# A change to a kernel

A Trainium2 kernel in Tile for eight cores. Each change is traced through the code before it is run; then its result is given, and at the end why.

## The inputs

From the reference program:

~~~python
kernel_name = 'mk_seq_preln_d1_jaxref_r4_aba6a8'
~~~

The reference program's inputs, by name, type and shape, before any split over the cores:

~~~text
L0_attn_x: bfloat16 [8, 1024, 256]
L0_attn_gamma: bfloat16 [256]
L0_attn_Wq: bfloat16 [256, 1024]
L0_attn_Wkv: bfloat16 [256, 2048]
L0_attn_W_bilinear: bfloat16 [16, 64, 64]
L0_attn_Wo: bfloat16 [1024, 256]
L0_ffn_ln1_g: bfloat16 [256]
L0_ffn_ln1_b: bfloat16 [256]
L0_ffn_w1: bfloat16 [1024, 256]
L0_ffn_b1: bfloat16 [1024]
L0_ffn_ln2_g: bfloat16 [1024]
L0_ffn_ln2_b: bfloat16 [1024]
L0_ffn_w2: bfloat16 [256, 1024]
L0_ffn_b2: bfloat16 [256]
~~~

## The kernel

This version passes the check below.

~~~python
import numpy as np
import concourse.bass as bass
import concourse.tile as tile
from concourse import mybir
FP32 = mybir.dt.float32
FP16 = mybir.dt.float16
BF16 = mybir.dt.bfloat16
ACT = mybir.ActivationFunctionType
ALU = mybir.AluOpType
AX = mybir.AxisListType
N = 1024
DIM = 256
NT = 8
NP = 8
EPS = 1e-5
def input_shard_spec():
    return {"L0_attn_x": (("core_a", "core_b", "hbm"), None, None)}
def _tables():
    d = 64
    theta = (1.0 / np.float32(10000.0) ** (np.arange(0, d, 2, dtype=np.float32) / np.float32(d))).astype(np.float32)
    fr = np.arange(N, dtype=np.float32)[:, None] * theta[None, :]
    emb = np.concatenate([fr, fr], axis=-1).astype(np.float32)
    c, s = np.cos(emb).T, np.sin(emb).T
    idx = np.arange(64)
    sgn = np.where(idx % 2 == 0, -1.0, 1.0)[:, None]
    cos2 = np.concatenate([c, c], 0)
    sin_signed = np.concatenate([s * sgn] * 2, 0)
    sin_partner = np.concatenate([s[idx ^ 1] * -sgn] * 2, 0)
    perm = (np.arange(128)[None, :] * 8 + np.arange(8)[:, None]).reshape(-1)
    tab = np.stack([cos2, sin_signed, sin_partner], 1)[:, :, perm].astype(np.float16)
    return tab
def kernel(tc, ins, outs):
    nc = tc.nc
    I = {k[3:]: v[tuple(slice(None) for _ in v.shape)] for k, v in ins.items()}
    out = outs[0]
    tab_np = _tables()
    tab_d = nc.inline_tensor(tab_np, name="rope_tab")
    eye_d = nc.inline_tensor(np.eye(128, dtype=np.float16), name="eye16")
    from contextlib import ExitStack
    with ExitStack() as st:
        cp = st.enter_context(tc.sbuf_pool(name="const", bufs=1))
        wp = st.enter_context(tc.sbuf_pool(name="work", bufs=2))
        dp = st.enter_context(tc.tile_pool(name="dram", bufs=1, space=bass.MemoryType.DRAM))
        psS = st.enter_context(tc.psum_pool(name="psS", bufs=3))
        psM = st.enter_context(tc.psum_pool(name="psM", bufs=2))
        evacs = []
        def late(f, *a, **k):
            evacs.append(lambda: f(*a, **k))
        def flush():
            for f in evacs:
                f()
            evacs.clear()
        qlive = set()
        held = [0]
        used = [0]
        def mtile(shape, dt=FP32):
            return psM.tile(shape, dt, name="m", tag="m")
        ET = mybir.EngineType
        st.enter_context(tc.manual_schedule(engines={ET.PE, ET.DVE, ET.Activation, ET.Pool, ET.SP}))
        x_sb = cp.tile([128, NT, DIM], BF16, name="x_sb")
        xv = I["attn_x"][0].rearrange("(p t) d -> p t d", p=128)
        wq = cp.tile([128, 2, 1024], BF16, name="wq")
        wkv = cp.tile([128, 2, 2048], BF16, name="wkv")
        wkv_v = I["attn_Wkv"].rearrange("(c p) n -> p c n", p=128)
        ident = cp.tile([128, 128], FP16, name="ident")
        identb = cp.tile([128, 128], BF16, name="identb")
        vecs = cp.tile([128, 6, 2], BF16, name="vecs")
        tab = cp.tile([128, 3, 1024], FP16, name="tab")
        bd = cp.tile([128, NP, 128], BF16, name="bd")
        bdp = cp.tile([128, NP, 128], BF16, name="bdp")
        wo = cp.tile([128, 8, DIM], BF16, name="wo")
        b1f = cp.tile([128, 8], FP32, name="b1f")
        hv = cp.tile([128, 3, 8], BF16, name="hv")
        b2bc = cp.tile([128, DIM], BF16, name="b2bc")
        wt = wp.tile([128, 2, 8, DIM], BF16, name="g", tag="g", bufs=1)
        wz = wp.tile([128, 2, 8, DIM], BF16, name="gq", tag="gq", bufs=1)
        w1t = wt[:, 0].rearrange("p a b -> p (a b)")
        w2t = wt[:, 1].rearrange("p a b -> p (a b)")
        neg = wz[:, 0].rearrange("p a b -> p (a b)")
        nc.sync.dma_start(out=x_sb[:, 0:4], in_=xv[:, 0:4])
        nc.scalar.dma_start(out=x_sb[:, 4:8], in_=xv[:, 4:8])
        nc.gpsimd.dma_start(out=ident[:], in_=eye_d[:, :])
        nc.vector.memset(bd[:], 0.0)
        nc.vector.memset(bdp[:], 0.0)
        nc.gpsimd.dma_start(out=vecs[:, 0, :], in_=I["attn_gamma"].rearrange("(c p) -> p c", p=128), allow_slow_non_contiguous=True)
        nc.sync.dma_start(out=wkv[:, :, 0:1024], in_=wkv_v[:, :, 0:1024])
        nc.scalar.dma_start(out=wq[:], in_=I["attn_Wq"].rearrange("(c p) n -> p c n", p=128))
        nc.sync.dma_start(out=tab[:], in_=tab_d[:, :, :])
        W = I["attn_W_bilinear"]
        for par in range(2):
            o = 64 * par
            wv_ = W[par::2].rearrange("q d e -> d q e")
            (nc.sync if par else nc.scalar).dma_start(out=bd[o:o + 64, :, o:o + 64], in_=wv_)
            (nc.sync if par else nc.scalar).dma_start(out=bdp[o:o + 64:2, :, o:o + 64], in_=wv_[1::2])
            (nc.sync if par else nc.scalar).dma_start(out=bdp[o + 1:o + 64:2, :, o:o + 64], in_=wv_[0::2])
        def late_loads():
            nc.sync.dma_start_transpose(out=w1t.rearrange("p (a b) -> p a b", a=2), in_=I["ffn_w1"])
            nc.sync.dma_start_transpose(out=wt[:, 1], in_=I["ffn_w2"])
        def late_loads2():
            nc.gpsimd.dma_start(out=wkv[:, :, 1024:2048], in_=wkv_v[:, :, 1024:2048])
            nc.gpsimd.dma_start(out=hv[:, 1, :], in_=I["ffn_ln2_g"].rearrange("(c p) -> p c", p=128), allow_slow_non_contiguous=True)
            nc.gpsimd.dma_start(out=hv[:, 2, :], in_=I["ffn_ln2_b"].rearrange("(c p) -> p c", p=128), allow_slow_non_contiguous=True)
            nc.gpsimd.dma_start(out=vecs[:, 1, :], in_=I["ffn_ln1_g"].rearrange("(c p) -> p c", p=128), allow_slow_non_contiguous=True)
            nc.gpsimd.dma_start(out=vecs[:, 2, :], in_=I["ffn_ln1_b"].rearrange("(c p) -> p c", p=128), allow_slow_non_contiguous=True)
            nc.gpsimd.dma_start(out=hv[:, 0, :], in_=I["ffn_b1"].rearrange("(c p) -> p c", p=128), allow_slow_non_contiguous=True)
            nc.gpsimd.dma_start(out=b2bc[:], in_=I["ffn_b2"].partition_broadcast(128))
            nc.gpsimd.dma_start(out=wo[:], in_=I["attn_Wo"].rearrange("(c p) n -> p c n", p=128))
        st6 = cp.tile([128, NT, 6], FP32, name="st6")
        mv = cp.tile([128, NT, 2], FP32, name="mv")
        rr = cp.tile([128, NT], FP32, name="rr")
        xnT = cp.tile([128, 2, N], FP16, name="xnT")
        xh = cp.tile([128, NT, DIM], FP16, name="xh")
        gam = cp.tile([128, 2], FP32, name="gam")
        nc.gpsimd.tensor_copy(out=identb[:], in_=ident[:])
        mhalf = cp.tile([128, NT], FP32, name="mhalf")
        nc.gpsimd.memset(mhalf[:], -0.5)
        nc.gpsimd.tensor_copy(out=gam[:], in_=vecs[:, 0, :])
        def double_rstd(r, var, n):
            nc.gpsimd.tensor_scalar(out=r, in0=var, scalar1=1.0 + EPS, scalar2=EPS * EPS, op0=ALU.mult, op1=ALU.add)
            nc.gpsimd.tensor_tensor(out=r, in0=r, in1=mhalf[:, 0:n], op=ALU.pow)
        for h in range(2):
            for t in range(4 * h, 4 * h + 4):
                nc.vector.bn_stats(out=st6[:, t, :], in_=x_sb[:, t, :])
                nc.vector.bn_aggr(out=mv[:, t, :], in_=st6[:, t, :])
            double_rstd(rr[:, 4 * h:4 * h + 4], mv[:, 4 * h:4 * h + 4, 1], 4)
        for h in range(2):
            for t in range(4 * h, 4 * h + 4):
                nc.vector.tensor_scalar(out=xh[:, t, :], in0=x_sb[:, t, :], scalar1=mv[:, t, 0:1],
                                        scalar2=rr[:, t:t + 1], op0=ALU.subtract, op1=ALU.mult)
            for c in range(2):
                pt = mtile([128, 512], FP16)
                for i in range(4):
                    t = 4 * h + i
                    nc.tensor.transpose(out=pt[:, i * 128:(i + 1) * 128], in_=xh[:, t, c * 128:(c + 1) * 128], identity=ident[:])
                if c == 0:
                    nc.vector.tensor_scalar(out=xnT[:, c, h * 512:(h + 1) * 512], in0=pt[:], scalar1=gam[:, c:c + 1], scalar2=None, op0=ALU.mult)
                else:
                    nc.scalar.activation(out=xnT[:, c, h * 512:(h + 1) * 512], in_=pt[:], func=ACT.Copy, scale=gam[:, c:c + 1])
        kt = cp.tile([128, NP, N], FP16, name="kt")
        va = cp.tile([128, NT, 16, 65], FP16, name="va")
        qt = cp.tile([128, NP, 512], FP16, name="qt")
        nc.gpsimd.memset(va[:, :, :, 64:65], 1.0)
        def g_k(p):
            kraw = wp.tile([128, N], FP16, name="kraw")
            for j in range(2):
                while held[0] or used[0]:
                    yield
                ps = mtile([128, 512])
                used[0] = 1
                for c in range(2):
                    nc.tensor.matmul(ps[:], wkv[:, c, p * 128:(p + 1) * 128], xnT[:, c, j * 512:(j + 1) * 512], start=c == 0, stop=c == 1)
                late(nc.scalar.copy, out=kraw[:, j * 512:(j + 1) * 512], in_=ps[:])
                yield
            kc = wp.tile([128, N], FP16, name="kc")
            ks = wp.tile([128, N], FP16, name="ks")
            for j in range(2):
                s = slice(j * 512, (j + 1) * 512)
                e = nc.vector if p == 0 else nc.gpsimd
                e.tensor_tensor(out=kc[:, s], in0=kraw[:, s], in1=tab[:, 0, s], op=ALU.mult)
                e.tensor_tensor(out=ks[:, s], in0=kraw[:, s], in1=tab[:, 2, s], op=ALU.mult)
            yield
            yield
            yield
            for j in range(2):
                while held[0] or used[0]:
                    yield
                ps = mtile([128, 512])
                used[0] = 1
                nc.tensor.matmul(ps[:], bd[:, p, :], kc[:, j * 512:(j + 1) * 512], start=True, stop=False)
                nc.tensor.matmul(ps[:], bdp[:, p, :], ks[:, j * 512:(j + 1) * 512], start=False, stop=True)
                if j == 0 and p > 0:
                    late(nc.scalar.mul, out=kt[:, p, j * 512:(j + 1) * 512], in_=ps[:], mul=0.125)
                else:
                    late(nc.vector.tensor_scalar, out=kt[:, p, j * 512:(j + 1) * 512], in0=ps[:], scalar1=0.125, scalar2=None, op0=ALU.mult)
                yield
        def g_v(p):
            for tb in range(2):
                while held[0] or used[0]:
                    yield
                ps = mtile([128, 4, 128])
                used[0] = 1
                for i in range(4):
                    t = tb * 4 + i
                    for c in range(2):
                        nc.tensor.matmul(ps[:, i, :], xnT[:, c, t * 128:(t + 1) * 128],
                                         wkv[:, c, 1024 + p * 128:1024 + (p + 1) * 128], start=c == 0, stop=c == 1)
                late(nc.scalar.copy, out=va[:, tb * 4:(tb + 1) * 4, 2 * p:2 * p + 2, 0:64],
                     in_=ps[:].rearrange("p i (h d) -> p i h d", h=2))
                yield
        def g_q(p, half):
            o = half * 512
            while held[0] or used[0] or len(qlive) >= 3:
                yield
            qlive.add((p, half))
            ps = mtile([128, 512])
            used[0] = 1
            for c in range(2):
                nc.tensor.matmul(ps[:], wq[:, c, p * 128:(p + 1) * 128], xnT[:, c, o:o + 512], start=c == 0, stop=c == 1)
            qraw = wp.tile([128, 512], FP16, name="qraw", bufs=3)
            late(nc.scalar.copy, out=qraw[:], in_=ps[:])
            yield
            qsw = wp.tile([128, 512], FP16, name="qsw", bufs=3)
            nc.sync.dma_start(out=qsw[0:128:2, :], in_=qraw[1:128:2, :])
            nc.sync.dma_start(out=qsw[1:128:2, :], in_=qraw[0:128:2, :])
            qa = wp.tile([128, 512], FP16, name="qa", bufs=3)
            eq = nc.vector if (p, half) == (0, 0) else nc.gpsimd
            eq.tensor_tensor(out=qa[:], in0=qraw[:], in1=tab[:, 0, o:o + 512], op=ALU.mult)
            yield
            yield
            yield
            yield
            yield
            qb = wp.tile([128, 512], FP16, name="qb")
            eq.tensor_tensor(out=qb[:], in0=qsw[:], in1=tab[:, 1, o:o + 512], op=ALU.mult)
            qlive.discard((p, half))
            eq.tensor_tensor(out=qt[:, p, :], in0=qa[:], in1=qb[:], op=ALU.add)
            yield
        w1q = cp.tile([128, 2, 1024], BF16, name="w1q")
        gp = cp.tile([128, 8, 256], FP16, name="gp")
        g1s = cp.tile([128, 2, 2], FP32, name="g1s")
        dbc = cp.tile([128, DIM], FP32, name="dbc")
        sc = cp.tile([128, 8], FP32, name="sc")
        ones_bf = cp.tile([128, 1], BF16, name="ones_bf")
        ones16c = cp.tile([128, 1], FP16, name="ones16c")
        onesf = wp.tile([128, 256], FP32, name="onesf", tag="x1")
        ones16 = cp.tile([128, 128], FP16, name="ones16")
        ab = cp.tile([128, 2], FP32, name="ab")
        mn = cp.tile([128, 2], FP32, name="mn")
        g2f = cp.tile([128, 8, 1], FP32, name="g2f")
        def g_prep():
            nc.gpsimd.memset(ones_bf[:], 1.0 / 1024)
            nc.gpsimd.memset(ones16c[:], 1.0 / 1024)
            nc.gpsimd.memset(onesf[:], 1.0)
            nc.gpsimd.memset(ones16[:], 1.0 / 1024)
            nc.gpsimd.tensor_copy(out=b1f[:], in_=hv[:, 0, :])
            nc.gpsimd.tensor_copy(out=g2f[:, :, 0], in_=hv[:, 1, :])
            bb = wp.tile([128, 8, 128], BF16, name="bb", tag="aT")
            nc.gpsimd.tensor_copy(out=bb[:], in_=hv[:, 2, :].unsqueeze(2).to_broadcast([128, 8, 128]))
            while held[0] or used[0]:
                yield
            pm = mtile([128, 2])
            used[0] = 1
            held[0] = 1
            nc.tensor.matmul(pm[:], onesf[:, 0:128], ab[:], start=True, stop=True)
            yield
            nc.vector.tensor_scalar(out=mn[:], in0=pm[:], scalar1=1.0 / (1024 * 256), scalar2=EPS, op0=ALU.mult, op1=ALU.max)
            held[0] = 0
            nc.vector.reciprocal(out=sc[:, 0:2], in_=mn[:])
            nc.vector.reciprocal(out=sc[:, 2:4], in_=sc[:, 0:2])
            yield
            nc.gpsimd.tensor_scalar(out=sc[:, 4:5], in0=sc[:, 1:2], scalar1=sc[:, 1:2], scalar2=-1.0, op0=ALU.mult, op1=ALU.mult)
            nc.gpsimd.tensor_scalar(out=sc[:, 5:6], in0=sc[:, 4:5], scalar1=-EPS, scalar2=None, op0=ALU.mult)
            nc.gpsimd.tensor_scalar(out=g1s[:, 0, :], in0=vecs[:, 1, :], scalar1=sc[:, 2:3], scalar2=None, op0=ALU.mult)
            nc.gpsimd.tensor_scalar(out=g1s[:, 1, :], in0=vecs[:, 2, :], scalar1=sc[:, 2:3], scalar2=None, op0=ALU.mult)
            for src, dst, k in ((w2t, wz[:, 1].rearrange("p a b -> p (a b)"), 1),
                                (w1t, w1q[:].rearrange("p a b -> p (a b)"), 0)):
                nc.vector.tensor_scalar(out=neg, in0=src, scalar1=sc[:, k:k + 1], scalar2=-0.5, op0=ALU.mult, op1=ALU.is_lt)
                yield
                nc.vector.tensor_scalar(out=dst, in0=src, scalar1=sc[:, k:k + 1], scalar2=0.5, op0=ALU.mult, op1=ALU.is_gt)
                yield
                nc.vector.tensor_tensor(out=dst, in0=dst, in1=neg, op=ALU.subtract)
                yield
            w2q = wz[:, 1]
            g2 = xh
            for c in range(8):
                nc.vector.tensor_scalar(out=g2[:, c, :], in0=w2q[:, c, :], scalar1=g2f[:, c, :], scalar2=None, op0=ALU.mult)
                if c % 4 == 3:
                    yield
            yield
            while held[0] or used[0]:
                yield
            pc = mtile([128, DIM])
            used[0] = 1
            held[0] = 1
            for c in range(8):
                nc.tensor.matmul(pc[:], ones16[:], g2[:, c, :], start=c == 0, stop=c == 7)
            yield
            csum = wp.tile([128, DIM], FP16, name="csum", tag="qraw", bufs=3)
            nc.vector.tensor_copy(out=csum[:], in_=pc[:])
            held[0] = 0
            yield
            for c in range(8):
                nc.vector.tensor_tensor(out=gp[:, c, 0:DIM], in0=g2[:, c, :], in1=csum[:], op=ALU.subtract)
                if c % 2 == 1:
                    yield
            while held[0] or used[0]:
                yield
            pd = mtile([128, DIM])
            used[0] = 1
            held[0] = 1
            for c in range(8):
                nc.tensor.matmul(pd[:], bb[:, c, :], w2q[:, c, :], start=c == 0, stop=c == 7)
            yield
            nc.vector.scalar_tensor_tensor(out=dbc[:], in0=pd[:], scalar=sc[:, 3:4], in1=b2bc[:], op0=ALU.mult, op1=ALU.add)
            held[0] = 0
            yield
        SENDS = ((0, 4), (4, 6), (6, 7), (7, 8))
        every = [dp.tile([8, 128, t1 - t0, DIM], BF16, name=f"every{t0}") for t0, t1 in SENDS]
        obuf = cp.tile([128, NT, DIM], BF16, name="obuf")
        x1d = {}
        posted = set()
        out_ready = set()
        normed = set()
        def g_post(t, attn, hslot, hTt):
            aT = wp.tile([128, 8, 128], FP16, name="aT", tag="aT")
            nc.sync.dma_start_transpose(out=aT[:], in_=attn)
            yield
            yield
            yield
            yield
            while held[0] or used[0]:
                yield
            py = mtile([128, DIM])
            held[0] = 1
            used[0] = 1
            for c in range(8):
                nc.tensor.matmul(py[:], aT[:, c, :], wo[:, c, :], start=c == 0, stop=False)
            nc.tensor.matmul(py[:], identb[:], x_sb[:, t, :], start=False, stop=True)
            yield
            x1 = wp.tile([128, DIM], FP32, name="x1")
            late(nc.scalar.copy, out=x1[:], in_=py[:])
            held[0] = 0
            yield
            s6 = wp.tile([128, 6], FP32, name="s6")
            m2 = wp.tile([128, 2], FP32, name="m2")
            r2 = wp.tile([128, 2], FP32, name="r2")
            nc.vector.bn_stats(out=s6[:], in_=x1[:])
            nc.vector.bn_aggr(out=m2[:], in_=s6[:])
            double_rstd(r2[:, 0:1], m2[:, 1:2], 1)
            nc.gpsimd.tensor_scalar(out=r2[:, 1:2], in0=m2[:, 0:1], scalar1=r2[:, 0:1], scalar2=-1.0, op0=ALU.mult, op1=ALU.mult)
            yield
            xd = wp.tile([128, DIM], FP32, name="xd", bufs=5)
            nc.gpsimd.tensor_tensor(out=xd[:], in0=x1[:], in1=dbc[:], op=ALU.add)
            x1d[t] = xd
            yield
            xh1 = wp.tile([128, DIM], FP16, name="xh1")
            late(nc.scalar.activation, out=xh1[:], in_=x1[:], func=ACT.Identity, scale=r2[:, 0:1], bias=r2[:, 1:2])
            yield
            while held[0] or used[0]:
                yield
            pt = mtile([128, 2, 128], FP16)
            used[0] = 1
            for c in range(2):
                nc.tensor.transpose(out=pt[:, c, :], in_=xh1[:, c * 128:(c + 1) * 128], identity=ident[:])
            for c in range(2):
                o = hTt[:, c, hslot * 128:(hslot + 1) * 128]
                late(nc.scalar.activation, out=o, in_=pt[:, c, :], func=ACT.Identity,
                     scale=g1s[:, 0, c:c + 1], bias=g1s[:, 1, c:c + 1])
            posted.add(t)
            yield
        def up1(o, hTs, hc):
            for c in range(2):
                nc.tensor.matmul(o, w1q[:, c, hc * 128:(hc + 1) * 128], hTs[:, c], start=c == 0, stop=c == 1)
        bursts = []
        def g_ffn(tiles, hTt):
            n = 128 * len(tiles)
            while not posted.issuperset(tiles):
                yield
            g = wp.tile([128, 8, 512], FP16, name="g", tag="g", bufs=1)
            gq = wp.tile([128, 8, 512], BF16, name="gq", tag="gq", bufs=1)
            def burst():
                S = psS.tile([128, N], FP32, name="S", tag="S")
                for hc in range(8):
                    o = S[:, (hc % 2) * 512:(hc % 2) * 512 + n]
                    up1(o, hTt[:, :, 0:n], hc)
                    nc.scalar.activation(out=g[:, hc, 0:n], in_=o, func=ACT.Gelu, bias=b1f[:, hc:hc + 1])
                    nc.gpsimd.tensor_tensor(out=gq[:, hc, 0:n], in0=g[:, hc, 0:n], in1=g[:, hc, 0:n], op=ALU.mult)
            bursts.append(burst)
            for _ in range(3 + len(tiles)):
                yield
            for i, t in enumerate(tiles):
                s = slice(i * 128, (i + 1) * 128)
                while held[0] or used[0]:
                    yield
                pq = mtile([128, 2])
                held[0] = 1
                used[0] = 1
                for hc in range(8):
                    nc.tensor.matmul(pq[:, 0:1], g[:, hc, s], ones16c[:], start=hc == 0, stop=hc == 7)
                for hc in range(8):
                    nc.tensor.matmul(pq[:, 1:2], gq[:, hc, s], ones_bf[:], start=hc == 0, stop=hc == 7)
                yield
                q = wp.tile([128, 4], FP32, name="q4")
                nc.scalar.copy(out=q[:, 0:2], in_=pq[:])
                held[0] = 0
                nc.gpsimd.tensor_tensor(out=q[:, 2:3], in0=q[:, 0:1], in1=q[:, 0:1], op=ALU.mult)
                nc.gpsimd.tensor_tensor(out=q[:, 2:3], in0=q[:, 2:3], in1=q[:, 1:2], op=ALU.subtract)
                nc.gpsimd.tensor_scalar(out=q[:, 1:2], in0=q[:, 2:3], scalar1=sc[:, 4:5], scalar2=sc[:, 5:6], op0=ALU.mult, op1=ALU.add)
                nc.gpsimd.tensor_tensor(out=q[:, 3:4], in0=q[:, 1:2], in1=mhalf[:, 0:1], op=ALU.pow)
                while held[0] or used[0]:
                    yield
                po = mtile([128, 256])
                held[0] = 1
                used[0] = 1
                for hc in range(8):
                    nc.tensor.matmul(po[:], g[:, hc, s], gp[:, hc, :], start=hc == 0, stop=hc == 7)
                yield
                nc.vector.scalar_tensor_tensor(out=obuf[:, t, :], in0=po[:], scalar=q[:, 3:4], in1=x1d[t][:], op0=ALU.mult, op1=ALU.add)
                held[0] = 0
                out_ready.add(t)
                yield
        attA = cp.tile([128, 4, 1024], FP16, name="attA")
        attn = {t: cp.tile([128, 1024], FP16, name=f"attn{t}") for t in range(4, 6)}
        for t in range(4):
            attn[t] = attA[:, t]
        attn[6], attn[7] = attA[:, 0], attA[:, 1]
        hA = cp.tile([128, 2, 512], FP16, name="hA")
        hB = cp.tile([128, 2, 512], FP16, name="hB")
        units = [(p, t) for p in range(NP) for t in range(4)] + [(p, t) for t in range(4, 8) for p in range(NP)]
        LAG = 5
        starts = {}
        deadline = {}
        def at(slot, gen, due=None):
            starts.setdefault(slot, []).append(gen)
            deadline[gen] = slot if due is None else due
        gk = {p: g_k(p) for p in range(NP)}
        gq_ = {(p, h): g_q(p, h) for p in range(NP) for h in range(2)}
        gv = {p: g_v(p) for p in range(NP)}
        for p in range(NP):
            b = 8 * p
            at(max(b - 18, 0), gk[p], b - 4)
            at(max(b - 20, 0), gq_[p, 0], b - 6)
            at(max(b - 6, 0), gv[p], b + 6)
            at(36 + 4 * p, gq_[p, 1], 40 + 4 * p)
        at(10, g_prep(), 0)
        for i in range(4):
            at(2 * LAG + 4 * ((28 + i) // 2 + 1) + 1 + 2 * (i % 2), g_post(i, attn[i][:] if i >= 4 else attn[i], i, hA))
        at(86, g_ffn([0, 1, 2, 3], hA))
        for i in range(4, 6):
            at(2 * LAG + 4 * (4 * i + 4) + 1, g_post(i, attn[i][:], i - 4, hB))
        Pt, PTs, Ss, Os = {}, {}, {}, {}
        def finish(g):
            if g in active:
                active.remove(g)
            used[0] = 0
            flush()
            for _ in g:
                flush()
                used[0] = 0
            flush()
        def qk(s):
            p, t = units[s // 2]
            if s % 2 == 0:
                finish(gk[p])
                finish(gq_[p, t // 4])
            par, tl = s % 2, t % 4
            r = slice(64 * par, 64 * par + 64)
            S = psS.tile([128, N], FP32, name="S", tag="S")
            Ss[s] = S
            for j in range(2):
                nc.tensor.matmul(S[:, j * 512:(j + 1) * 512], qt[r, p, tl * 128:(tl + 1) * 128],
                                 kt[r, p, j * 512:(j + 1) * 512], start=True, stop=True)
        nms = {}
        def soft_max(s):
            nm = nms[s] = wp.tile([128, 1], FP32, name="nm", bufs=6)
            nc.vector.tensor_reduce(out=nm[:], in_=Ss[s][:], axis=AX.X, op=ALU.max, negate=True)
        def soft_exp(s):
            u, par = s // 2, s % 2
            if par == 0:
                Pt[u] = wp.tile([128, 2, N], FP16, name="P", tag="P", bufs=3)
            P, S = Pt[u], Ss.pop(s)
            nc.scalar.activation(out=P[:, par, :], in_=S[:], func=ACT.Exp, bias=nms.pop(s)[:, 0:1])
            if u == 63:
                if par == 0:
                    PTs[u] = wp.tile([128, 16, 128], FP16, name="PT", tag="PT", bufs=6)
                nc.sync.dma_start_transpose(out=PTs[u][:, 8 * par:8 * par + 8, :], in_=P[:, par, :])
            elif par == 1:
                PTs[u] = wp.tile([128, 16, 128], FP16, name="PT", tag="PT", bufs=6)
                nc.sync.dma_start_transpose(out=PTs[u][:], in_=P[:].rearrange("p a n -> p (a n)"))
        def pv(s):
            u, par = s // 2, s % 2
            p, t = units[u]
            if par == 0 and u % 2 == 0:
                Os[u // 2] = mtile([128, 2, 2, 65])
            PT, O = PTs[u], Os[u // 2]
            for c in range(8):
                nc.tensor.matmul(O[:, u % 2, par, :], PT[:, par * 8 + c, :], va[:, c, 2 * p + par, :], start=c == 0, stop=c == 7)
            if par == 1:
                PTs.pop(u)
        rcs = {}
        def norm_r(w):
            rcs[w] = wp.tile([128, 2, 2, 1], FP32, name="rc", bufs=3)
            nc.vector.reciprocal(out=rcs[w][:], in_=Os[w][:, :, :, 64:65])
        def norm_m(w):
            O = Os.pop(w)
            rc = rcs.pop(w)
            (p, t), (p2, t2) = units[2 * w], units[2 * w + 1]
            if t == t2:
                nc.vector.tensor_tensor(out=attn[t][:, p * 128:(p + 2) * 128].rearrange("p (a h d) -> p a h d", a=2, h=2),
                                        in0=O[:, :, :, 0:64], in1=rc[:].to_broadcast([128, 2, 2, 64]), op=ALU.mult)
            else:
                nc.vector.tensor_tensor(out=attA[:, t:t + 2, p * 128:(p + 1) * 128].rearrange("p a (h d) -> p a h d", h=2),
                                        in0=O[:, :, :, 0:64], in1=rc[:].to_broadcast([128, 2, 2, 64]), op=ALU.mult)
            for v in (2 * w, 2 * w + 1):
                normed.add(units[v])
        active = []
        k0, q0 = gk[0], gq_[0, 0]
        def step(g):
            used[0] = 0
            next(g)
            flush()
        step(q0)
        step(k0)
        step(k0)
        step(k0)
        step(q0)
        late_loads()
        late_loads2()
        step(k0)
        step(k0)
        step(k0)
        step(k0)
        junk = wz[:, 1].rearrange("p a b -> p (a b)")
        for _ in range(5):
            step(q0)
        for k in range(2):
            nc.scalar.activation(out=junk, in_=wt[:, k].rearrange("p a b -> p (a b)"), func=ACT.Abs, accum_out=ab[:, k:k + 1])
        finish(q0)
        finish(k0)
        qk(0)
        qk(1)
        for g, n in ((gq_[1, 0], 1), (gk[1], 3), (gq_[1, 0], 1)):
            for _ in range(n):
                step(g)
        active.extend((gq_[1, 0], gk[1]))
        def slot(s):
            used[0] = 0
            w = (s - 2 * LAG) // 4 - 1
            due = (s - 2 * LAG) % 4 == 0 and w >= 0
            soft_max(s)
            if due:
                norm_r(w)
                norm_m(w)
            if s + 2 < 128:
                qk(s + 2)
            if 0 <= s - 2 * LAG < 128:
                pv(s - 2 * LAG)
            active.extend(g for g in starts.pop(s, []) if g not in active)
            for g in sorted(active, key=lambda g: deadline.get(g, 0)):
                try:
                    next(g)
                except StopIteration:
                    active.remove(g)
            soft_exp(s)
            flush()
            while bursts:
                bursts.pop(0)()
        ov = out.rearrange("b (p t) d -> b p t d", p=128)
        is0 = nc.sync.partition_id() == 0
        groups = [list(range(8))]
        def send(cc, sem, k):
            t0, t1 = SENDS[k]
            e = every[k]
            inc = cc.remote_dma_broadcast_einops(e[:].rearrange("r p t d -> r p (t d)"), obuf[:, t0:t1, :].rearrange("p t d -> p (t d)"),
                                                 remote_sem=sem, repeat="R p f -> S R p f")
            cc.wait_inc(sem, inc, acquire=[e[:]])
        def store(k, r=slice(0, 8)):
            t0, t1 = SENDS[k]
            nc.sync.dma_start(out=ov[r, :, t0:t1, :], in_=every[k][r], cond=is0)
        storesA = list(range(8))
        def g_storeA():
            while storesA:
                r = storesA.pop()
                store(0, slice(r, r + 1))
                yield
                yield
        ffn45 = g_ffn([4, 5], hB)
        for s in range(128):
            if s >= 112 and ffn45 is not None and posted.issuperset((4, 5)):
                with tc.collective(replica_groups=groups, shared_outs=[every[0][:]], sems=1) as cc:
                    send(cc, cc.sems[0], 0)
                active.append(ffn45)
                ffn45 = None
                gst = g_storeA()
                at(s + 4, gst)
            slot(s)
        assert ffn45 is None and not starts
        active.remove(gst)
        for g in list(active):
            finish(g)
        for r in storesA:
            store(0, slice(r, r + 1))
        def post_ln(t, py):
            x1 = wp.tile([128, DIM], FP32, name="x1")
            nc.vector.tensor_tensor(out=x1[:], in0=py, in1=x_sb[:, t, :], op=ALU.add)
            s6 = wp.tile([128, 6], FP32, name="s6")
            m2 = wp.tile([128, 2], FP32, name="m2")
            r2 = wp.tile([128, 1], FP32, name="r2")
            nc.vector.bn_stats(out=s6[:], in_=x1[:])
            nc.vector.bn_aggr(out=m2[:], in_=s6[:])
            double_rstd(r2[:], m2[:, 1:2], 1)
            return x1, m2, r2
        def post_xh(t, x1, m2, r2):
            xh1 = wp.tile([128, DIM], FP16, name="xh1")
            nc.vector.tensor_scalar(out=xh1[:], in0=x1[:], scalar1=m2[:, 0:1], scalar2=r2[:], op0=ALU.subtract, op1=ALU.mult)
            pt = mtile([128, 2, 128], FP16)
            for c in range(2):
                nc.tensor.transpose(out=pt[:, c, :], in_=xh1[:, c * 128:(c + 1) * 128], identity=ident[:])
            o = hB[:, :, (t - 4) * 128:(t - 3) * 128]
            nc.vector.tensor_scalar(out=o[:, 0], in0=pt[:, 0, :], scalar1=g1s[:, 0, 0:1], scalar2=g1s[:, 1, 0:1], op0=ALU.mult, op1=ALU.add)
            nc.scalar.activation(out=o[:, 1], in_=pt[:, 1, :], func=ACT.Identity, scale=g1s[:, 0, 1:2], bias=g1s[:, 1, 1:2])
        def post_xd(t, x1):
            xd = wp.tile([128, DIM], FP32, name="xd", bufs=5)
            nc.vector.tensor_tensor(out=xd[:], in0=x1[:], in1=dbc[:], op=ALU.add)
            x1d[t] = xd
        gt = wp.tile([128, 8, 512], FP16, name="g", tag="g", bufs=1)
        gqt = wp.tile([128, 8, 512], BF16, name="gq", tag="gq", bufs=1)
        def ffn_up(t):
            i = t - 6
            gs = slice(i * 128, (i + 1) * 128)
            S = psS.tile([128, N], FP32, name="S", tag="S")
            for hc in range(8):
                o = S[:, (hc % 2) * 512 + (hc // 2) * 128:(hc % 2) * 512 + (hc // 2 + 1) * 128]
                up1(o, hB[:, :, (t - 4) * 128:(t - 3) * 128], hc)
                nc.scalar.activation(out=gt[:, hc, gs], in_=o, func=ACT.Gelu, bias=b1f[:, hc:hc + 1])
            for h in range(2):
                nc.vector.tensor_tensor(out=gqt[:, 4 * h:4 * h + 4, gs], in0=gt[:, 4 * h:4 * h + 4, gs], in1=gt[:, 4 * h:4 * h + 4, gs], op=ALU.mult)
        def ffn_down(t):
            i = t - 6
            gs = slice(i * 128, (i + 1) * 128)
            W = psS.tile([128, N], FP32, name="S", tag="S")
            pq, po = W[:, 0:2], W[:, 512:768]
            for hc in range(8):
                nc.tensor.matmul(pq[:, 0:1], gt[:, hc, gs], ones16c[:], start=hc == 0, stop=hc == 7)
            for hc in range(8):
                nc.tensor.matmul(pq[:, 1:2], gqt[:, hc, gs], ones_bf[:], start=hc == 0, stop=hc == 7)
            for hc in range(8):
                nc.tensor.matmul(po, gt[:, hc, gs], gp[:, hc, :], start=hc == 0, stop=hc == 7)
            return pq, po
        def ffn_scale(pq):
            q = wp.tile([128, 4], FP32, name="q4")
            nc.vector.tensor_copy(out=q[:, 0:2], in_=pq)
            nc.vector.scalar_tensor_tensor(out=q[:, 2:3], in0=q[:, 0:1], scalar=q[:, 0:1], in1=q[:, 1:2], op0=ALU.mult, op1=ALU.subtract)
            nc.vector.tensor_scalar(out=q[:, 1:2], in0=q[:, 2:3], scalar1=sc[:, 4:5], scalar2=sc[:, 5:6], op0=ALU.mult, op1=ALU.add)
            nc.gpsimd.tensor_tensor(out=q[:, 3:4], in0=q[:, 1:2], in1=mhalf[:, 0:1], op=ALU.pow)
            return q
        def ffn_out(t, po, q):
            nc.vector.scalar_tensor_tensor(out=obuf[:, t, :], in0=po, scalar=q[:, 3:4], in1=x1d[t][:], op0=ALU.mult, op1=ALU.add)
        aT6 = wp.tile([128, 8, 128], FP16, name="aT", tag="aT")
        nc.scalar.activation(out=sc[:, 6:7], in_=sc[:, 0:1], func=ACT.Gelu)
        def norm(w):
            norm_r(w)
            norm_m(w)
        for v in range(128 - 2 * LAG, 126):
            w = (v // 2) // 2
            if v % 4 == 0 and v > 128 - 2 * LAG and w - 1 in Os:
                norm(w - 1)
            pv(v)
            if v == 121:
                pt6 = psS.tile([128, N], FP32, name="S", tag="S")[:, 0:512].bitcast(FP16).rearrange("p (c n) -> p c n", c=8)
                for c in range(8):
                    nc.tensor.transpose(out=pt6[:, c, :], in_=attn[6][:, c * 128:(c + 1) * 128], identity=ident[:])
                nc.scalar.copy(out=aT6[:], in_=pt6)
            if v == 123:
                py6 = psS.tile([128, N], FP32, name="S", tag="S")[:, 0:DIM]
                for c in range(8):
                    nc.tensor.matmul(py6, aT6[:, c, :], wo[:, c, :], start=c == 0, stop=c == 7)
                ln6 = post_ln(6, py6)
        aT7 = wp.tile([128, 8, 128], FP16, name="aT", tag="aT")
        pt7 = mtile([128, 8, 128], FP16)
        for c in range(6):
            nc.tensor.transpose(out=pt7[:, c, :], in_=attn[7][:, c * 128:(c + 1) * 128], identity=ident[:])
        nc.scalar.copy(out=aT7[:, 0:6, :], in_=pt7[:, 0:6, :])
        pv(126)
        pv(127)
        norm(31)
        py7 = psS.tile([128, N], FP32, name="S", tag="S")[:, 0:DIM]
        for c in range(6):
            nc.tensor.matmul(py7, aT7[:, c, :], wo[:, c, :], start=c == 0, stop=False)
        pt8 = mtile([128, 2, 128], FP16)
        for c in range(2):
            nc.tensor.transpose(out=pt8[:, c, :], in_=attn[7][:, 768 + c * 128:896 + c * 128], identity=ident[:])
        nc.vector.tensor_copy(out=aT7[:, 6:8, :], in_=pt8[:])
        post_xh(6, *ln6)
        for c in range(6, 8):
            nc.tensor.matmul(py7, aT7[:, c, :], wo[:, c, :], start=False, stop=c == 7)
        ln7 = post_ln(7, py7)
        ffn_up(6)
        post_xd(6, ln6[0])
        cc_ctx = tc.collective(replica_groups=groups, shared_outs=[e[:] for e in every[1:]], sems=3)
        with cc_ctx as cc:
            send(cc, cc.sems[0], 1)
            store(1)
            pq6, po6 = ffn_down(6)
            q6 = ffn_scale(pq6)
            post_xh(7, *ln7)
            post_xd(7, ln7[0])
            ffn_out(6, po6, q6)
            send(cc, cc.sems[1], 2)
            store(2)
            ffn_up(7)
            pq7, po7 = ffn_down(7)
            q7 = ffn_scale(pq7)
            ffn_out(7, po7, q7)
            send(cc, cc.sems[2], 3)
            store(3)
~~~

## The check

Each version is built for the chip and then run in the instruction-level simulator with its race detector on. The run must end, and the outputs must be finite and agree with the reference within bounds. A version can fail by a data race, a semaphore race, a deadlock, NaN or inf, wrong values, a read of memory that it has not written, or a refusal by the build. The simulator fills memory that was never written with NaN and refuses most reads of bytes that still belong to an earlier tile. Tile gives a tile its slot at its first write; tiles of one tag take their slots in the order in which the code first writes them, while other ready work may be reordered; a deadlock over slots is found when the kernel is built. The race detector takes semaphore waits and drains, with what follows from them, as order. Queue order serves between TensorE's matmuls and transposes, except in the row-tile case below; on another engine it does not order a compute instruction's write after an earlier compute instruction's read, whatever the distance. It also counts as data races, when nothing orders them, two engines on one PSUM bank and 32-partition quadrant, reads included; two matmuls from different row tiles of one tiling mode into one bank and quadrant; and two Pool instructions in which different Q7 cores both read or both write the same 16 partitions, the cores being counted from each operand's start partition. A wait on an engine's compute instruction covers its earlier compute instructions. Most reads of SBUF or PSUM bytes last written under another tensor's name are refused, padding included.

## Change 1, to the kernel above

~~~diff
--- before.py
+++ after.py
@@ -346,8 +346,8 @@
                 o = hTt[:, c, hslot * 128:(hslot + 1) * 128]
                 late(nc.scalar.activation, out=o, in_=pt[:, c, :], func=ACT.Identity,
                      scale=g1s[:, 0, c:c + 1], bias=g1s[:, 1, c:c + 1])
+            yield
             posted.add(t)
-            yield
         def up1(o, hTs, hc):
             for c in range(2):
                 nc.tensor.matmul(o, w1q[:, c, hc * 128:(hc + 1) * 128], hTs[:, c], start=c == 0, stop=c == 1)
@@ -531,10 +531,11 @@
             if due:
                 norm_r(w)
                 norm_m(w)
+            flush()
+            if 0 <= s - 2 * LAG < 128:
+                pv(s - 2 * LAG)
             if s + 2 < 128:
                 qk(s + 2)
-            if 0 <= s - 2 * LAG < 128:
-                pv(s - 2 * LAG)
             active.extend(g for g in starts.pop(s, []) if g not in active)
             for g in sorted(active, key=lambda g: deadline.get(g, 0)):
                 try:
@@ -542,7 +543,6 @@
                 except StopIteration:
                     active.remove(g)
             soft_exp(s)
-            flush()
             while bursts:
                 bursts.pop(0)()
         ov = out.rearrange("b (p t) d -> b p t d", p=128)
@@ -574,6 +574,7 @@
                 gst = g_storeA()
                 at(s + 4, gst)
             slot(s)
+        flush()
         assert ffn45 is None and not starts
         active.remove(gst)
         for g in list(active):
~~~

### Trace

1. Hunks in order.
   - `g_post`: the final `yield` moves ahead of `posted.add(t)`; this touches `posted`, and through it `hA`/`hB`, `g_ffn` and the trigger for `ffn45`.
   - `slot`: `flush()` now follows `norm_m`, and `pv` moves ahead of `qk`. PSUM tags "m" (2 slots) and "S" (3 slots) are concerned, and every `late` target.
   - `slot`: the `flush()` after `soft_exp(s)` is gone, so bursts run with evacuations pending.
   - After the 128-slot loop a `flush()` is added.

2. Is any late result read before it is issued? An evacuation queued by a generator in slot s is issued in slot s+1, before the generators resume. `g_q` queues the `qraw` copy and yields; its next step issues the `qsw` DMAs. `g_k` queues both halves of `kraw`, and the multiply is one step later. `x1`, `xh1` and `hTt` each have a yield before their reader. The flush at the top of the slot closes these.

3. `va` and `pv`: group p is first read by `pv(8p)` in slot 8p+10. A `g_v` step in slot 8p+9 leaves a copy pending, but `flush()` stands before `pv(s - 2 * LAG)`. `kt` and `qt` reach `qk` through `finish`, which also flushes first. Ordered.

4. `hA` into the burst: `pt` is evacuated by late activations. With the old placement of `posted.add`, the burst could have read `hA` ahead of the pending flush. Now `posted.add(t)` runs in the next slot, after that slot's flush, so `up1` reads issued writes.

5. Tag "m", middle trip: O holds one slot, a generator tile from slot s-1 the other. In slot s the order is `norm_m`, flush, `pv`. If due, the old O is read and the old generator tile copied before the new O is written; the next generator matmul then takes the other slot. That copy sits on ScalarE behind `soft_exp(s-1)`, whose `qk(s-1)` was issued in slot s-3. No cycle.

6. `g_post` clears `held[0]` while the `py` copy is only queued. Could another generator take a third "m" tile in that slot? Its matmul would wait for a copy issued in the next slot, behind `soft_exp` of the current one. That exp needs only earlier `qk` work, so TensorE unblocks.

7. The dangerous form is that case with a burst in the same slot: TensorE blocked, Gelu behind it, and the `py` copy behind Gelu on ScalarE. Running the posts: starts 71, 73, 75, 77; contention puts post 0's `pt` at 81, post 3's `py` at 83 and its `pt` at 88, `posted` at 89. The first burst is in slot 89. Post 4 starts at 91, with `py` at 95 and its late copy at 96. The second burst comes after post 5 has finished. Neither burst meets a pending `py`.

8. Does the later `posted` upset the tail? `g_ffn` takes `pq` at 97 (96 is held by post 4), and its four tiles end about 108. Post 5 starts at 107: `py` 111, `x1` 112, stats 113, `xd` 114, `xh1` 115, `pt` 116, `posted` 117. So the trigger fires at s = 118 and `at(s + 4, gst)` is 122, popped before 127; `not starts` holds. `gst` yields twice per store for eight stores, so it is still active for `active.remove(gst)`.

9. `ffn45`: burst 118, five yields to 122, `pq` 123, `po` 124, `obuf` 125, `pq` 126, `po` 127. `held[0]` is 1 at loop end, but `finish` resumes that same generator, which writes `obuf[:, 5]` and clears it. `send(..., 1)` comes later. `obuf` 0 to 3 were issued about slot 108, before send 0 at 118.

10. `pv` before `qk`: `pv(s-10)` needs a PT whose exp was issued no later than slot s-9. "S" still holds S(s), S(s+1), S(s+2). `finish` inside `qk` now runs beside a fresh O, and each of its tiles is flushed at once: two "m" slots suffice.

11. Pool tags: `r2`, `x1` and `xh1` live one slot longer, while two-buffer reuse is at least four slots away and the tile framework waits for releases. `qlive` and the `qraw` order are unchanged in sequence.

12. Forecast: a pass. The riskiest access is the burst's read of `hA`, closed by the `yield` before `posted.add(t)`; the remaining doubt is a slot cycle around a pending `py`, which the slot counts rule out.

Verdict before the run: it passes the check (chance of passing: 86 in 100).

### Result

The version passed the check.

## Why change 1 passed

A near version read memory that it had not written, or went out of bounds:

~~~text
concourse.bass_interp.WorkerFailure: Worker process crashed during simulation: 1 (exit code 1), 2 (exit code 1), 3 (exit code 1), 4 (exit code 1), 5 (exit code 1), 6 (exit code 1), 7 (exit code 1), 8 (exit code 1)
Worker 1 raised RuntimeError: Attempt to read data for sbuf tensor hA_226 (id: 47) accessed memory that's partially uninitialized
(The other workers' errors are in this exception's `raised`, and on stderr.)
~~~

From that version to this one:

~~~diff
--- before.py
+++ after.py
@@ -347,6 +347,6 @@
                 late(nc.scalar.activation, out=o, in_=pt[:, c, :], func=ACT.Identity,
                      scale=g1s[:, 0, c:c + 1], bias=g1s[:, 1, c:c + 1])
+            yield
             posted.add(t)
-            yield
         def up1(o, hTs, hc):
             for c in range(2):
~~~

The riskiest read is `up1(o, hTt[:, :, 0:n], hc)` in the first burst, which takes all 512 columns of `hA`. `g_post` writes those columns through `late(...)`, so nothing is emitted until a `flush()`. The change removes the `flush()` between `soft_exp(s)` and `while bursts:` and puts one after `norm_m`, so work queued in a slot is emitted in the next slot, after that slot's bursts.

What keeps this right is the `yield` now standing before `posted.add(t)`. Post 3 queues its two activations in slot 88 and marks itself in slot 89, after that slot's `flush()`. `g_ffn` sorts after it (deadline 86 against 77), so it sees the full set in slot 89, and the burst reads columns already written.

The near version differs only in that order. There `posted.add(t)` ran in slot 88, `g_ffn` queued its burst in the same slot, and the burst was emitted ahead of tile 3's activations. The message, "sbuf tensor hA_226 ... partially uninitialized", fits: tiles 0 to 2 written, the last quarter not. It names no instruction; the reader is likely the burst's first matmul. `hB` was protected even there, since `posted.issuperset((4, 5))` is tested before the next `slot(s)`. The deciding rule, emission order with no read of unwritten memory, comes from the code and the message.

On a chip. No chip run of this version is shown, and a pass in the simulator leaves that open.

The trace in hindsight. The forecast was right. Step 4 decided it; step 7 supplies slots 88 and 89, and both recount. The bursts at 89 and 118 also recount.

Step 11 is false: "`r2`, `x1` and `xh1` live one slot longer". Only `r2` does. The emitted write and last read of `x1` both move one slot, and the write of `xh1` moves later while its transpose stays.

Step 5 is too general in "That copy sits on ScalarE": the second half of `kt` goes through `nc.vector.tensor_scalar`. There `soft_max` precedes the flush and needs a `qk` from an earlier slot, so no cycle follows.

The pass settles step 12's doubt about a slot cycle for this build. No step rested on left-out lines.

To carry over. When deferred writes are flushed later in a software-pipelined loop, check each flag that announces those writes: where a consumer can be emitted ahead of the flush that emits them, as one in the same slot can here, the flag must be set only after that flush.
